# A change to a kernel

A Trainium2 kernel in raw Bass. Each change is traced through the code before it is run; then its result is given, and at the end why.

## The inputs

The reference program's inputs, by name, type and shape:

~~~text
x: float32 [8, 128, 512]
itok_B_0_23: int32 [8]
condB_coeffs: float32 [8]
L0_cond_W: float32 [512, 512]
L0_cond_b: float32 [512]
L0_cond_lora_As: float32 [32, 512, 16]
L0_cond_lora_Bs: float32 [32, 16, 512]
L0_attn_Wq: float32 [512, 4096]
L0_attn_Wk: float32 [512, 1024]
L0_attn_Wv: float32 [512, 1024]
L0_attn_Wo: float32 [4096, 512]
L0_attn_bo: float32 [512]
L0_ffn_gate_w: float32 [513, 3]
L0_ffn_gate_b: float32 [3]
L0_ffn_w1: float32 [3, 512, 512]
L0_ffn_b1: float32 [3, 512]
L0_ffn_w2: float32 [3, 512, 512]
L0_ffn_b2: float32 [3, 512]
~~~

## The kernel

This version passes the check below. Parts that the changes do not touch are left out, as marked.

~~~python
from contextlib import ExitStack
import concourse.bass as bass
from concourse import mybir
ALU = mybir.AluOpType
ACT = mybir.ActivationFunctionType
F32 = mybir.dt.float32
F32R = mybir.dt.float32r
I32 = mybir.dt.int32
AX_X = mybir.AxisListType.X
P = 128
B = 8
C = 512
KT = C // P
NG = 8
REP = 4
R = 16
LORA_SCALE = 2.0
NE = 3
VISION = int(P * 0.3)
ITEMS = NG * B
WA = C + 2 * P
HEADS = REP + 1
MASKED = -1e30
LOOP_FROM, LOOP_TO, UNROLL = 4, 56, 4
STEPS = ITEMS + 4
PREP_AT = ITEMS - 4
UNITS = [(0, 0), (1, 0), (0, 1), (1, 1), (2, 0), (2, 1)]
def live(m):
    return not isinstance(m, int) or 0 <= m < ITEMS
def reached(eng, sem, value):
    if not isinstance(value, int) or value > 0:
        eng.wait_ge(sem, value)
def tiles_in(n):
    j = 2 * (n - ITEMS - 1) if isinstance(n, int) else -1
    return (j, j + 1) if j >= 0 else ()
def steps(eng, step):
    for n in range(LOOP_FROM):
        step(n, n % UNROLL)
    with eng.Fori(LOOP_FROM // UNROLL, LOOP_TO // UNROLL, 1) as i:
        for u in range(UNROLL):
            step(i * UNROLL + u, u)
    for n in range(LOOP_TO, STEPS):
        step(n, n % UNROLL)
def adaln_attention_moe(nc, x, itok, coeffs, W, bias, lora_As, lora_Bs, Wq, Wk, Wv, Wo, bo,
                        gate_w, gate_b, w1, b1, w2, b2,
                        c_cos, c_sin, c_mask, c_ident, c_lora, c_mean, c_first, out):
    with ExitStack() as ctx:
        place = [16512]
        def sb(name, cols, dt=F32, at=None):
            start = place[0] if at is None else at
            if at is None:
                place[0] += (cols * 4 + 31) // 32 * 32
            return nc.alloc_sbuf_tensor_at(name, [P, cols], dt, offset=start)
        acc = sb("acc", B * C)
        at_wa = place[0]
        wa_hi, wa_lo = sb("wa_hi", 8 * WA, F32R), sb("wa_lo", 8 * WA, F32R)
        at_wo = place[0]
        wo_hi, wo_lo = sb("wo_hi", 8 * C, F32R), sb("wo_lo", 8 * C, F32R)
        raw_a, raw_o = sb("raw_a", 2 * WA), sb("raw_o", 2 * C)
        ident = sb("ident", P)
        coef = sb("coef", 8)
        bias_rows = sb("bias_rows", P)
        bias_col = sb("bias_col", KT + NE * KT)
        lora_pick = sb("lora_pick", B)
        mean_w = sb("mean_w", 2 * P)
        first_row = sb("first_row", P)
        gate_raw = sb("gate_raw", KT * 4)
        gate_hl = sb("gate_hl", KT * 8, F32R)
        gate_ratio, gate_bias = sb("gate_ratio", NE), sb("gate_bias", NE)
        rs = sb("rs", B)
        router = sb("router", 560)
        chosen = sb("chosen", B * NE)
        b2_bc, magnitude = sb("b2_bc", NE * C), sb("magnitude", C)
        at_hT = place[0]
        hT = sb("hT", B * C)
        hs_hi, hs_lo = sb("hs_hi", 2 * C, F32R), sb("hs_lo", 2 * C, F32R)
        rot_c, rot_s = sb("rot_c", HEADS * P), sb("rot_s", HEADS * P)
        qk, qkT = sb("qk", HEADS * P), sb("qkT", HEADS * P)
        v_hi, v_lo = sb("v_hi", 4 * P, F32R), sb("v_lo", 4 * P, F32R)
        probs = sb("probs", C)
        pT_hi, pT_lo = sb("pT_hi", C, F32R), sb("pT_lo", C, F32R)
        oT_hi, oT_lo = sb("oT_hi", C, F32R), sb("oT_lo", C, F32R)
        cos_t, sin_t = sb("cos_t", HEADS * P), sb("sin_t", HEADS * P)
        mask = sb("mask", P)
        neg_max, row_sum, row_inv = sb("neg_max", 8), sb("row_sum", 8), sb("row_inv", 8)
        at_cond = place[0]
        xT, WT = sb("xT", KT * B * P), sb("WT", KT * C)
        la_raw, la = sb("la_raw", B * KT * R), sb("la", B * KT * R)
        lb, bo_bc = sb("lb", C), sb("bo_bc", C)
        W_sb = sb("W_sb", KT * C, at=at_wa + 4 * 4 * WA)
        u_T = sb("u_T", B * P, at=at_wo + 4 * 4 * C)
        h2T_hi = sb("h2T_hi", KT * B * P, F32R, at=at_cond)
        h2T_lo = sb("h2T_lo", KT * B * P, F32R, at=at_cond + 4 * KT * B * P)
        x2, x4, low, low3, high, h2_even = (sb(name, C, at=at_hT + 4 * C * i) for i, name in
                                            enumerate(("x2", "x4", "low", "low3", "high", "h2_even")))
        h2_odd = sb("h2_odd", C, at=at_cond + 8 * KT * B * P)
        h2_of = lambda r: h2_odd if r % 2 else h2_even
        late = [at_hT + 4 * C * 6]
        def sb_late(name, cols, dt=F32):
            late[0] += cols * 4
            assert late[0] <= at_cond
            return sb(name, cols, dt, at=late[0] - cols * 4)
        a_f = sb_late("a_f", 2 * C)
        a_hl = [(sb_late(f"a_hi{i}", KT * C, F32R), sb_late(f"a_lo{i}", KT * C, F32R)) for i in range(2)]
        assert max(place[0], at_cond + 8 * KT * B * P + 4 * C) <= nc.sbuf_usable_end
        psum = ctx.enter_context(nc.psum_tensor("psum", [P, 8 * 512], F32))
        def bank(i, lo=0, hi=512):
            return psum[:, i * 512 + lo:i * 512 + hi]
        Q_BANK, KV_BANK, T_BANK, H2_BANK, S_BANK, PT_BANK, PV_BANK, Y_BANK = range(8)
        DOWN_BANKS = (S_BANK, PT_BANK, T_BANK, H2_BANK)
        KT_AT = 2 * P
        def sem(name):
            return ctx.enter_context(nc.semaphore(name))
        s_x, s_W, s_const, s_lora, s_idx = ([sem("s_x0"), sem("s_x1")], sem("s_W"),
                                            sem("s_const"), sem("s_lora"), sem("s_idx"))
        s_issue, s_b2, s_bias, s_la = sem("s_issue"), sem("s_b2"), sem("s_bias"), sem("s_la")
        s_raw_a = [sem("s_raw_a0"), sem("s_raw_a1")]
        s_raw_o = [sem("s_raw_o0"), sem("s_raw_o1")]
        s_wa_hi, s_wa_lo, s_wo_hi, s_wo_lo = sem("s_wa_hi"), sem("s_wa_lo"), sem("s_wo_hi"), sem("s_wo_lo")
        s_tr, s_tr_act, s_tr_dve = sem("s_tr"), sem("s_tr_act"), sem("s_tr_dve")
        s_u, s_uT, s_cond, s_hT, s_acc0 = sem("s_u"), sem("s_uT"), sem("s_cond"), sem("s_hT"), sem("s_acc0")
        s_prep0, s_gate = sem("s_prep0"), sem("s_gate")
        s_hs_hi, s_hs_lo, s_qkv, s_v_hi, s_v_lo = (sem("s_hs_hi"), sem("s_hs_lo"), sem("s_qkv"),
                                                   sem("s_v_hi"), sem("s_v_lo"))
        s_rot, s_qk, s_T, s_qkT, s_S = sem("s_rot"), sem("s_qk"), sem("s_T"), sem("s_qkT"), sem("s_S")
        s_masked, s_max, s_exp, s_inv, s_probs = (sem("s_masked"), sem("s_max"), sem("s_exp"),
                                                   sem("s_inv"), sem("s_probs"))
        s_PT, s_pT_hi, s_pT_lo = sem("s_PT"), sem("s_pT_hi"), sem("s_pT_lo")
        s_PV, s_oT_hi, s_oT_lo = sem("s_PV"), sem("s_oT_hi"), sem("s_oT_lo")
        s_Y, s_acc = sem("s_Y"), sem("s_acc")
        s_x2, s_x4, s_lin, s_low, s_poly, s_abs = (sem("s_x2"), sem("s_x4"), sem("s_lin"), sem("s_low"),
                                                   sem("s_poly"), sem("s_abs"))
        s_h2T, s_h2_hi, s_h2_lo, s_logit = sem("s_h2T"), sem("s_h2_hi"), sem("s_h2_lo"), sem("s_logit")
        s_gmax, s_gexp, s_rank, s_pick, s_link = (sem("s_gmax"), sem("s_gexp"), sem("s_rank"),
                                                  sem("s_pick"), sem("s_link"))
        s_up, s_act, s_a_hi, s_a_lo, s_down, s_moe = (sem("s_up"), sem("s_act"), sem("s_a_hi"),
                                                      sem("s_a_lo"), sem("s_down"), sem("s_moe"))
        s_out = sem("s_out")
        s_link_pool = sem("s_link_pool")
        N_CONST = 13
        EXPERT0 = 4 * NG
        def load_a(eng, c, slot):
            reached(eng, s_wa_lo, c - 1)
            eng.sem_inc(s_issue, 1)
            to = raw_a[:, slot * WA:(slot + 1) * WA]
            if isinstance(c, int) and c >= EXPERT0:
                e, k = divmod(c - EXPERT0, KT)
                eng.dma_start(to[:, 0:C], w1[e, k * P:(k + 1) * P, :]).then_inc(s_raw_a[slot], 48)
                return
            rows, g = bass.ds((c & 3) * P, P), (c >> 2) & 7
            eng.dma_start(to[:, 0:C], Wq[rows, bass.ds(g * C, C)]).then_inc(s_raw_a[slot], 16)
            eng.dma_start(to[:, C:C + P], Wk[rows, bass.ds(g * P, P)]).then_inc(s_raw_a[slot], 16)
            eng.dma_start(to[:, C + P:WA], Wv[rows, bass.ds(g * P, P)]).then_inc(s_raw_a[slot], 16)
        def load_o(eng, c, slot):
            reached(eng, s_wo_lo, c - 1)
            eng.sem_inc(s_issue, 1)
            if isinstance(c, int) and c >= EXPERT0:
                e, k = divmod(c - EXPERT0, KT)
                src = w2[e, k * P:(k + 1) * P, :]
            else:
                src = Wo[bass.ds(c * P, P), :]
            eng.dma_start(raw_o[:, slot * C:(slot + 1) * C], src).then_inc(s_raw_o[slot], 16)
        def a_cols(c):
            return C if isinstance(c, int) and c >= EXPERT0 else WA
        def split_a_hi(c, slot):
            n = a_cols(c)
            nc.scalar.wait_ge(s_raw_a[slot], 24 * (c - slot) + 48)
            nc.scalar.copy(wa_hi[:, bass.ds((c & 7) * WA, n)],
                           raw_a[:, slot * WA:slot * WA + n]).then_inc(s_wa_hi, 1)
        def split_o_hi(c, slot):
            nc.scalar.wait_ge(s_raw_o[slot], 8 * (c - slot) + 16)
            nc.scalar.copy(wo_hi[:, bass.ds((c & 7) * C, C)],
                           raw_o[:, slot * C:(slot + 1) * C]).then_inc(s_wo_hi, 1)
        def split_a_lo(c, slot):
            n = a_cols(c)
            nc.gpsimd.wait_ge(s_wa_hi, c + 1)
            at = bass.ds((c & 7) * WA, n)
            nc.gpsimd.tensor_tensor(wa_lo[:, at], raw_a[:, slot * WA:slot * WA + n],
                                    wa_hi[:, at].bitcast(F32), ALU.subtract).then_inc(s_wa_lo, 1)
        def split_o_lo(c, slot):
            nc.gpsimd.wait_ge(s_wo_hi, c + 1)
            at = bass.ds((c & 7) * C, C)
            nc.gpsimd.tensor_tensor(wo_lo[:, at], raw_o[:, slot * C:(slot + 1) * C],
                                    wo_hi[:, at].bitcast(F32), ALU.subtract).then_inc(s_wo_lo, 1)
        def chunk_a(n):
            return (n >> 1) + 4
        def chunk_o(n):
            return ((n - 3) >> 1) + 4
        hT_v = hT[:].rearrange("p (b k t) -> p b k t", b=B, k=KT)
        xT_v = xT[:].rearrange("p (k b t) -> p k b t", k=KT, b=B)
        x_v = acc[:].rearrange("p (b k c) -> p b c k", b=B, k=P)
        W_v = W_sb[:].rearrange("p (o i c) -> p o c i", o=KT, c=KT)
        la_raw_v = la_raw[:].rearrange("p (b c r) -> p c b r", b=B, c=KT)
        swap = psum[:, 0:HEADS * P].rearrange("p (m two) -> p m two", two=2)[:, :, ::-1]
        PIECES = [(o, half) for half in range(2) for o in range(KT)]
        h2T_v = [t[:].rearrange("p (k b t) -> p k b t", k=KT, b=B) for t in (h2T_hi, h2T_lo)]
        cols = [0]
        def vec(n):
            cols[0] += n
            return router[:, cols[0] - n:cols[0]]
# ... lines 201 to 209 left out
        def over_e(v):
            return v.unsqueeze(2).to_broadcast([P, B, NE])
        def over_b(v):
            return v.unsqueeze(1).to_broadcast([P, B, NE])
        block = ctx.enter_context(nc.Block())
        @block.sync
        def _(sp):
# ... lines 217 to 230 left out
            def step(n, u):
                if isinstance(n, int) and n >= ITEMS:
                    load_a(sp, EXPERT0 + 4 + n - ITEMS, n % 2)
                elif u % 2 == 0:
                    load_a(sp, chunk_a(n), u // 2)
                if u % 2 == 1 and (not isinstance(n, int) or n >= 3):
                    load_o(sp, chunk_o(n), 1 - u // 2)
# ... lines 238 to 241 left out
            for r in range(B):
                sp.wait_ge(s_moe, 16 + r + 1)
                sp.dma_start(out[r], acc[:, r * C:(r + 1) * C]).then_inc(s_out, 16)
            sp.wait_ge(s_out, 16 * B)
        @block.scalar
        def _(act):
            act.dma_start(W_sb[:].rearrange("p (o i) -> p o i", o=KT),
                          W.rearrange("(o p) i -> p o i", p=P)).then_inc(s_W, 16)
            for to, src in (
# ... lines 251 to 256 left out
                    (bo_bc[:], bo.partition_broadcast(P))):
                act.dma_start(to, src).then_inc(s_const, 16)
            for j in range(0, 12, 2):
                act.wait_ge(s_tr, j + 1)
                if j < 8:
                    act.copy(xT_v[:, :, j, :], bank(j).rearrange("p (k t) -> p k t", k=KT)).then_inc(s_tr_act, 1)
                else:
                    act.copy(WT[:, (j - 8) * C:(j - 7) * C], bank(j - 8)).then_inc(s_tr_act, 1)
            for c in range(4):
# ... lines 266 to 269 left out
            act.wait_ge(s_bias, 2)
            for j, (o, half) in enumerate(PIECES):
                act.wait_ge(s_cond, j + 1)
                act.activation(hT_v[:, 4 * half:4 * half + 4, o, :],
                               bank((2 + j) % 8).rearrange("p (b t) -> p b t", b=4),
                               ACT.Identity, bias=bias_col[:, o:o + 1]).then_inc(s_hT, 1)
            def stage_h(m, u):
                reached(act, s_qkv, m - 1)
                if isinstance(m, int) and m == 0:
                    act.wait_ge(s_hT, len(PIECES))
                act.copy(hs_hi[:, u % 2 * C:(u % 2 + 1) * C], hT[:, bass.ds((m & 7) * C, C)]).then_inc(s_hs_hi, 1)
            stage_h(0, 0)
            def step(n, u):
                if live(n - 3):
                    act.wait_ge(s_PV, n - 2)
                    reached(act, s_Y, n - 3)
                    act.copy(oT_hi[:], bank(PV_BANK)).then_inc(s_oT_hi, 1)
                if live(n - 1):
                    act.wait_ge(s_T, n)
                    reached(act, s_S, n - 1)
                    act.copy(qkT[:, 0:C], bank(T_BANK))
                    act.copy(qkT[:, C:], bank(KV_BANK, KT_AT, KT_AT + P)).then_inc(s_qkT, 1)
                if isinstance(n, int) and PREP_AT + 1 < n:
                    h2T_evacuate(n - PREP_AT - 2)
                if live(n + 1):
                    stage_h(n + 1, u + 1)
                if isinstance(n, int) and n >= ITEMS:
                    split_a_hi(EXPERT0 + 4 + n - ITEMS, n % 2)
                elif u % 2 == 0:
                    split_a_hi(chunk_a(n), u // 2)
                if isinstance(n, int) and n == STEPS - 1:
                    act.wait_ge(s_Y, ITEMS)
                if u % 2 == 1 and (not isinstance(n, int) or n >= 3):
                    split_o_hi(chunk_o(n), 1 - u // 2)
                if live(n):
                    act.wait_ge(s_qkv, n + 1)
                    reached(act, s_PV, n - 3)
                    act.copy(v_hi[:, u * P:(u + 1) * P], bank(KV_BANK, P, 2 * P)).then_inc(s_v_hi, 1)
                if live(n - 2):
                    act.wait_ge(s_PT, n - 1)
                    reached(act, s_PV, n - 2)
                    act.copy(pT_hi[:], bank(PT_BANK)).then_inc(s_pT_hi, 1)
                if isinstance(n, int) and PREP_AT <= n:
                    terms(n - PREP_AT)
                if live(n - 1):
                    act.wait_ge(s_max, n)
                    q = (u + 1) % 2
                    for r in range(REP):
                        col = q * REP + r
                        ins = act.activation(probs[:, r * P:(r + 1) * P], probs[:, r * P:(r + 1) * P], ACT.Exp,
                                             bias=neg_max[:, col:col + 1], accum_out=row_sum[:, col:col + 1])
                    ins.then_inc(s_exp, 1)
                for j in tiles_in(n - 1):
                    expert(j)
            def terms(r):
                row = acc[:, r * C:(r + 1) * C]
                def linear(to, i):
                    return act.activation(to[:], row, ACT.Identity, scale=coef[:, i + 1:i + 2], bias=coef[:, i:i + 1])
                act.wait_ge(s_acc, ITEMS - B + r + 1)
                reached(act, s_poly, r)
                act.wait_ge(s_hs_lo, PREP_AT + 2)
                act.activation(x2[:], row, ACT.Square).then_inc(s_x2, 1)
                linear(low, 0)
                linear(low3, 2).then_inc(s_lin, 1)
                act.wait_ge(s_x2, r + 1)
                act.activation(x4[:], x2[:], ACT.Square)
                linear(high, 4).then_inc(s_x4, 1)
            def h2T_evacuate(r):
                act.wait_ge(s_h2T, r + 1)
                act.copy(h2T_v[0][:, :, r, :], bank(H2_BANK).rearrange("p (k t) -> p k t", k=KT)).then_inc(s_h2_hi, 1)
                act.activation(magnitude[:], h2_of(r)[:], ACT.Abs, accum_out=rs[:, r:r + 1]).then_inc(s_abs, 1)
            def expert(j):
                e, f = UNITS[j // 4][0], j % 4
                act.wait_ge(s_up, j + 1)
                reached(act, s_a_hi, j - 1)
                reached(act, s_a_lo, j - 1)
                func = (ACT.Tanh, ACT.Gelu, ACT.Silu)[e]
                act.activation(a_f[:, j % 2 * C:(j % 2 + 1) * C], bank(j % 2), func,
                               bias=bias_col[:, KT + e * KT + f:KT + e * KT + f + 1]).then_inc(s_act, 1)
            steps(act, step)
            h2T_evacuate(6)
            expert(4)
# ... lines 352 to 369 left out
        def _(dve):
            links = [0]
            def link(ins):
                links[0] += 1
                ins.then_inc(s_link, 1)
                dve.wait_ge(s_link, links[0])
            dve.memset(gate_raw[:], 0.0).then_inc(s_prep0, 1)
            for j in range(1, 12, 2):
                dve.wait_ge(s_tr, j + 1)
                if j < 8:
                    dve.tensor_copy(xT_v[:, :, j, :],
                                    bank(j).rearrange("p (k t) -> p k t", k=KT)).then_inc(s_tr_dve, 1)
                else:
                    dve.tensor_copy(WT[:, (j - 8) * C:(j - 7) * C], bank(j - 8)).then_inc(s_tr_dve, 1)
            dve.wait_ge(s_lora, 16 * 2 * B)
            dve.tensor_copy(la[:].rearrange("p (c b r) -> p c b r", c=KT, b=B), la_raw_v).then_inc(s_la, 1)
            for half in range(2):
                dve.wait_ge(s_u, half + 1)
                dve.tensor_tensor(u_T[:, half * C:(half + 1) * C].rearrange("p (b t) -> p b t", b=4),
                                  bank(half).rearrange("p (b t) -> p b t", b=4),
                                  lora_pick[:, 4 * half:4 * half + 4].unsqueeze(2).to_broadcast([P, 4, P]),
                                  ALU.mult).then_inc(s_uT, 1)
            dve.wait_ge(s_bias, 1)
            dve.tensor_copy(bias_col[:], bank(2, 0, KT + NE * KT)).then_inc(s_bias, 1)
            dve.wait_ge(s_gate, 16)
            gate_hl_v = gate_hl[:].rearrange("p (k s n) -> p k s n", k=KT, s=2)
            gate_v = gate_raw[:].rearrange("p (k n) -> p k n", k=KT)
            link(dve.tensor_copy(gate_hl_v[:, :, 0, :], gate_v))
            dve.tensor_tensor(gate_hl_v[:, :, 1, :], gate_v, gate_hl_v[:, :, 0, :].bitcast(F32), ALU.subtract)
            def stage_h(m, u):
                dve.wait_ge(s_hs_hi, m + 1)
                dve.tensor_tensor(hs_lo[:, u % 2 * C:(u % 2 + 1) * C], hT[:, bass.ds((m & 7) * C, C)],
                                  hs_hi[:, u % 2 * C:(u % 2 + 1) * C].bitcast(F32), ALU.subtract).then_inc(s_hs_lo, 1)
            stage_h(0, 0)
            def step(n, u):
                if live(n - 4):
                    dve.wait_ge(s_Y, n - 3)
                    if isinstance(n, int) and n == 4:
                        dve.wait_ge(s_acc0, 1)
                    row = acc[:, bass.ds(((n - 4) & 7) * C, C)]
                    dve.tensor_tensor(row, bank(Y_BANK), row, ALU.add).then_inc(s_acc, 1)
                if live(n - 2):
                    q = u % 2
                    dve.wait_ge(s_exp, n - 1)
                    reached(dve, s_probs, n - 3)
                    dve.reciprocal(row_inv[:, q * REP:(q + 1) * REP], row_sum[:, q * REP:(q + 1) * REP]).then_inc(s_inv, 1)
                if live(n - 3):
                    dve.wait_ge(s_oT_hi, n - 2)
                    dve.tensor_tensor(oT_lo[:], bank(PV_BANK), oT_hi[:].bitcast(F32), ALU.subtract).then_inc(s_oT_lo, 1)
                if isinstance(n, int) and PREP_AT + 1 < n:
                    h2T_evacuate(n - PREP_AT - 2)
                if live(n + 1):
                    stage_h(n + 1, u + 1)
                if isinstance(n, int) and PREP_AT < n:
                    polynomial(n - PREP_AT - 1)
                if live(n):
                    dve.wait_ge(s_v_hi, n + 1)
                    dve.tensor_tensor(v_lo[:, u * P:(u + 1) * P], bank(KV_BANK, P, 2 * P),
                                      v_hi[:, u * P:(u + 1) * P].bitcast(F32), ALU.subtract).then_inc(s_v_lo, 1)
                    reached(dve, s_qk, n)
                    dve.tensor_tensor(rot_c[:], psum[:, 0:HEADS * P], cos_t[:], ALU.mult)
                    dve.tensor_tensor(rot_s[:].rearrange("p (m two) -> p m two", two=2), swap,
                                      sin_t[:].rearrange("p (m two) -> p m two", two=2), ALU.mult).then_inc(s_rot, 1)
                if live(n - 2):
                    dve.wait_ge(s_pT_hi, n - 1)
                    dve.tensor_tensor(pT_lo[:], bank(PT_BANK), pT_hi[:].bitcast(F32), ALU.subtract).then_inc(s_pT_lo, 1)
                if live(n - 1):
                    q = (u + 1) % 2
                    dve.wait_ge(s_S, n)
                    reached(dve, s_PT, n - 1)
                    scores = probs[:].rearrange("p (r s) -> p r s", r=REP)
                    dve.tensor_tensor(scores, bank(S_BANK).rearrange("p (r s) -> p r s", r=REP),
                                      mask[:].unsqueeze(1).to_broadcast([P, REP, P]), ALU.add).then_inc(s_masked, 1)
                    dve.wait_ge(s_masked, n)
                    reached(dve, s_exp, n - 2)
                    dve.tensor_reduce(neg_max[:, q * REP:(q + 1) * REP], scores, AX_X, ALU.max,
                                      negate=True).then_inc(s_max, 1)
                for j in tiles_in(n - 1):
                    expert_hi(j)
            def polynomial(r):
                h2 = h2_of(r)
                dve.wait_ge(s_acc, ITEMS - B + r + 1)
                reached(dve, s_h2T, r - 1)
                reached(dve, s_abs, r - 1)
                link(dve.tensor_scalar(h2[:], acc[:, r * C:(r + 1) * C], coef[:, 7:8], coef[:, 6:7], ALU.mult, ALU.add))
                dve.wait_ge(s_x4, r + 1)
                link(dve.tensor_tensor(h2[:], h2[:], x2[:], ALU.mult))
                link(dve.tensor_tensor(h2[:], h2[:], high[:], ALU.add))
                link(dve.tensor_tensor(h2[:], h2[:], x4[:], ALU.mult))
                dve.wait_ge(s_low, r + 1)
                dve.tensor_tensor(h2[:], h2[:], low[:], ALU.add).then_inc(s_poly, 1)
            def h2T_evacuate(r):
                dve.wait_ge(s_h2_hi, r + 1)
                dve.tensor_tensor(h2T_v[1][:, :, r, :], bank(H2_BANK).rearrange("p (k t) -> p k t", k=KT),
                                  h2T_v[0][:, :, r, :].bitcast(F32), ALU.subtract).then_inc(s_h2_lo, 1)
            def expert_hi(j):
                dve.wait_ge(s_act, j + 1)
                reached(dve, s_down, 4 * (j // 4 - 1))
                dve.tensor_copy(a_hl[j // 4 % 2][0][:, j % 4 * C:(j % 4 + 1) * C], a_f[:, j % 2 * C:(j % 2 + 1) * C]).then_inc(s_a_hi, 1)
            def route():
                tt = lambda to, a, b_, op: link(dve.tensor_tensor(to, a, b_, op))
                dve.wait_ge(s_logit, 1)
                logit = bank(PV_BANK, 0, 8 * B).rearrange("p (b s n) -> p b s n", b=B, s=2)
                link(dve.tensor_copy(g_log, logit[:, :, 0, 0:NE]))
                tt(g_log, logit[:, :, 1, 0:NE], g_log, ALU.add)
                link(dve.tensor_copy(g_stat, bank(Y_BANK, 0, 2 * B)))
                link(dve.tensor_scalar(g_vis, g_stat[:, B:2 * B], 1e-8, None, ALU.add))
                link(dve.reciprocal(g_vis, g_vis))
                tt(g_ratio, g_stat[:, 0:B], g_vis, ALU.mult)
                tt(g_t3, over_e(g_ratio), over_b(gate_ratio[:]), ALU.mult)
                tt(g_log, g_log, g_t3, ALU.add)
                tt(g_log, g_log, over_b(gate_bias[:]), ALU.add)
                link(dve.tensor_reduce(g_m, g_log, AX_X, ALU.max))
                dve.tensor_tensor(g_sub3, g_log, over_e(g_m), ALU.subtract).then_inc(s_gmax, 1)
                dve.wait_ge(s_gexp, 1)
                link(dve.tensor_reduce(g_den, g_exp3, AX_X, ALU.add))
                link(dve.reciprocal(g_den, g_den))
                tt(g_prob, g_exp3, over_e(g_den), ALU.mult)
                p0, p1, p2 = (g_prob[:, :, e] for e in range(NE))
                dve.tensor_tensor(g_a01, p0, p1, ALU.is_ge)
                dve.tensor_tensor(g_a02, p0, p2, ALU.is_ge)
                dve.tensor_tensor(g_a12, p1, p2, ALU.is_ge)
                link(dve.tensor_reduce(g_top, g_prob, AX_X, ALU.max))
                tt(g_a, p0, p1, ALU.max)
                tt(g_i, p0, p1, ALU.min)
                tt(g_j, g_a, p2, ALU.min)
                tt(g_snd, g_i, g_j, ALU.max)
                for to, a in ((g_n01, g_a01), (g_n02, g_a02), (g_n12, g_a12)):
                    link(dve.tensor_scalar(to, a, -1.0, 1.0, ALU.mult, ALU.add))
                for e, (f0, f1, l0, l1) in enumerate(((g_a01, g_a02, g_n01, g_n02), (g_n01, g_a12, g_a01, g_n12),
                                                      (g_n02, g_n12, g_a02, g_a12))):
                    dve.tensor_tensor(g_rank[:, 0, :, e], f0, f1, ALU.mult)
                    link(dve.tensor_tensor(g_t3[:, :, e], l0, l1, ALU.mult))
                tt(g_t3, g_t3, g_rank[:, 0], ALU.add)
                dve.tensor_scalar(g_rank[:, 1], g_t3, -1.0, 1.0, ALU.mult, ALU.add).then_inc(s_rank, 1)
                tt(g_den, g_top, g_snd, ALU.add)
                link(dve.tensor_scalar(g_den, g_den, 1e-8, None, ALU.add))
                link(dve.reciprocal(g_den, g_den))
                tt(g_top, g_top, g_den, ALU.mult)
                tt(g_snd, g_snd, g_den, ALU.mult)
                dve.wait_ge(s_pick, 1)
                picked = bank(Y_BANK, 64, 64 + 2 * B * NE).rearrange("p (i b e) -> p i b e", i=2, e=NE)
                tt(g_t3, picked[:, 0], over_e(g_top), ALU.mult)
                tt(g_u3, picked[:, 1], over_e(g_snd), ALU.mult)
                tt(chosen_v, g_t3, g_u3, ALU.add)
            def add_bias(j):
                e, r = UNITS[j // 4][0], 4 * UNITS[j // 4][1] + j % 4
                row = acc[:, r * C:(r + 1) * C]
                link(dve.scalar_tensor_tensor(out=row, in0=b2_bc[:, e * C:(e + 1) * C],
                                              scalar=chosen[:, r * NE + e:r * NE + e + 1], in1=row,
                                              op0=ALU.mult, op1=ALU.add))
            def add_expert(j):
                e, r = UNITS[j // 4][0], 4 * UNITS[j // 4][1] + j % 4
                row = acc[:, r * C:(r + 1) * C]
                dve.wait_ge(s_down, j + 1)
                dve.scalar_tensor_tensor(out=row, in0=bank(DOWN_BANKS[j % 4]),
                                         scalar=chosen[:, r * NE + e:r * NE + e + 1], in1=row,
                                         op0=ALU.mult, op1=ALU.add).then_inc(s_moe, 1)
                dve.wait_ge(s_moe, j + 1)
            steps(dve, step)
            h2T_evacuate(6)
            polynomial(7)
            expert_hi(4)
            expert_hi(5)
            expert_hi(6)
            h2T_evacuate(7)
            expert_hi(7)
            route()
            dve.wait_ge(s_b2, 16)
            for i in range(6):
                for t in range(4):
                    add_bias(4 * i + t)
                    add_expert(4 * i + t)
                if i < 4:
                    for t in range(4):
                        expert_hi(4 * (i + 2) + t)
        @block.gpsimd
        def _(pool):
            pool.wait_ge(s_prep0, 1)
            pool.dma_start(gate_raw[:].rearrange("p (k n) -> p k n", k=KT)[:, :, 0:NE],
                           gate_w[0:C].rearrange("(k p) n -> p k n", p=P)).then_inc(s_gate, 16)
            pool.dma_start(b2_bc[:], b2.rearrange("e c -> (e c)").partition_broadcast(P)).then_inc(s_b2, 16)
            for c in range(4):
                split_a_lo(c, c % 2)
            pool.wait_ge(s_const, 16 * N_CONST)
            pool.wait_ge(s_tr, 8)
            acc_v = acc[:].rearrange("p (b c) -> p b c", b=B)
            pool.tensor_tensor(acc_v, acc_v, bo_bc[:].unsqueeze(1).to_broadcast([P, B, C]), ALU.add).then_inc(s_acc0, 1)
            for c in range(4):
                split_o_lo(c, c % 2)
            def step(n, u):
                if live(n - 2):
                    q = u % 2
                    pool.wait_ge(s_inv, n - 1)
                    v = probs[:].rearrange("p (r s) -> p r s", r=REP)
                    pool.tensor_tensor(v, v, row_inv[:, q * REP:(q + 1) * REP].unsqueeze(2).to_broadcast([P, REP, P]),
                                       ALU.mult).then_inc(s_probs, 1)
                if isinstance(n, int) and n >= ITEMS:
                    split_a_lo(EXPERT0 + 4 + n - ITEMS, n % 2)
                elif u % 2 == 0:
                    split_a_lo(chunk_a(n), u // 2)
                if u % 2 == 1 and (not isinstance(n, int) or n >= 3):
                    split_o_lo(chunk_o(n), 1 - u // 2)
                if live(n):
                    pool.wait_ge(s_rot, n + 1)
                    reached(pool, s_T, n)
                    pool.tensor_tensor(qk[:], rot_c[:], rot_s[:], ALU.add).then_inc(s_qk, 1)
                for j in tiles_in(n - 1):
                    expert_lo(j)
                if isinstance(n, int) and PREP_AT <= n:
                    r = n - PREP_AT
                    pool.wait_ge(s_lin, r + 1)
                    pool.tensor_tensor(low3[:], low3[:], x2[:], ALU.mult).then_inc(s_link_pool, 1)
                    pool.wait_ge(s_link_pool, r + 1)
                    pool.tensor_tensor(low[:], low[:], low3[:], ALU.add).then_inc(s_low, 1)
            def expert_lo(j):
                pool.wait_ge(s_a_hi, j + 1)
                a_hi, a_lo = a_hl[j // 4 % 2]
                at = slice(j % 4 * C, (j % 4 + 1) * C)
                pool.tensor_tensor(a_lo[:, at], a_f[:, j % 2 * C:(j % 2 + 1) * C],
                                   a_hi[:, at].bitcast(F32), ALU.subtract).then_inc(s_a_lo, 1)
            steps(pool, step)
            expert_lo(4)
            expert_lo(5)
            split_o_lo(EXPERT0 + 5, 1)
            expert_lo(6)
            expert_lo(7)
            split_o_lo(EXPERT0 + 6, 0)
            split_o_lo(EXPERT0 + 7, 1)
            for j in range(8, 24):
# ... lines 600 to 605 left out
        def _(pe):
            def three(to, pairs, first=True, last=True):
                for i, (s_h, s_l, m_h, m_l) in enumerate(pairs):
                    pe.matmul(to, s_h, m_h, start=first and i == 0, stop=False)
                    pe.matmul(to, s_h, m_l, start=False, stop=False)
                    ins = pe.matmul(to, s_l, m_h, start=False, stop=last and i == len(pairs) - 1)
                return ins
            pe.wait_ge(s_const, 16 * N_CONST)
            for j in range(12):
# ... lines 615 to 618 left out
                if j >= 8:
                    pe.wait_ge(s_tr_dve if j % 2 else s_tr_act, (j - 8) // 2 + 1)
                for k in range(4):
                    src = x_v[:, j, k, :] if j < 8 else W_v[:, k, j - 8, :]
                    ins = pe.transpose(bank(j % 8, k * P, (k + 1) * P), src, ident[:])
                ins.then_inc(s_tr, 1)
# ... lines 625 to 628 left out
            for half in range(2):
# ... lines 630 to 632 left out
                ins.then_inc(s_u, 1)
            n_bias = KT + NE * KT
            pe.transpose(bank(2, 0, n_bias), bias_rows[0:n_bias, :], ident[0:n_bias, 0:n_bias]).then_inc(s_bias, 1)
            pe.wait_ge(s_bias, 2)
            for j, (o, half) in enumerate(PIECES):
                for k in range(KT):
                    pe.matmul(bank((2 + j) % 8), WT[:, k * C + o * P:k * C + (o + 1) * P],
                              xT[:, k * B * P + half * C:k * B * P + (half + 1) * C],
                              start=(k == 0), stop=False)
                pe.wait_ge(s_uT, 2 if j >= 6 else half + 1)
                pe.matmul(bank((2 + j) % 8), lb[:, o * P:(o + 1) * P], u_T[:, half * C:(half + 1) * C],
                          start=False, stop=True).then_inc(s_cond, 1)
            def transposes(m, u):
                pe.wait_ge(s_qk, m + 1)
                for r in range(HEADS):
                    to = bank(T_BANK, r * P, (r + 1) * P) if r < REP else bank(KV_BANK, KT_AT, KT_AT + P)
                    ins = pe.transpose(to, qk[:, r * P:(r + 1) * P], ident[:])
                ins.then_inc(s_T, 1)
            def project(n, u):
                pe.wait_ge(s_hs_lo, n + 1)
                pe.wait_ge(s_wa_lo, (n >> 3) * 4 + 4)
                q = u % 2 * C
                half = ((n >> 3) & 1) * (4 * WA)
                h = [(hs_hi[:, q + k * P:q + (k + 1) * P], hs_lo[:, q + k * P:q + (k + 1) * P]) for k in range(KT)]
                three(bank(Q_BANK), [(*h[k], wa_hi[:, bass.ds(half + k * WA, C)], wa_lo[:, bass.ds(half + k * WA, C)])
                                     for k in range(KT)])
                reached(pe, s_qkT, n)
                three(bank(KV_BANK, 0, 2 * P),
                      [(*h[k], wa_hi[:, bass.ds(half + k * WA + C, 2 * P)],
                        wa_lo[:, bass.ds(half + k * WA + C, 2 * P)]) for k in range(KT)]).then_inc(s_qkv, 1)
            def probs_transposes(m):
                pe.wait_ge(s_probs, m + 1)
                reached(pe, s_pT_lo, m)
                for r in range(REP):
                    ins = pe.transpose(bank(PT_BANK, r * P, (r + 1) * P), probs[:, r * P:(r + 1) * P], ident[:])
                ins.then_inc(s_PT, 1)
            def scores(m):
                pe.wait_ge(s_qkT, m + 1)
                reached(pe, s_masked, m)
                for r in range(REP):
                    ins = pe.matmul(bank(S_BANK, r * P, (r + 1) * P), qkT[:, r * P:(r + 1) * P],
                                    qkT[:, C:C + P], start=True, stop=True)
                ins.then_inc(s_S, 1)
            def output(m):
                pe.wait_ge(s_oT_lo, m + 1)
                pe.wait_ge(s_wo_lo, (m >> 3) * 4 + 4)
                reached(pe, s_acc, m)
                half = ((m >> 3) & 1) * (4 * C)
                three(bank(Y_BANK), [(oT_hi[:, r * P:(r + 1) * P], oT_lo[:, r * P:(r + 1) * P],
                                      wo_hi[:, bass.ds(half + r * C, C)], wo_lo[:, bass.ds(half + r * C, C)])
                                     for r in range(REP)]).then_inc(s_Y, 1)
            def values(m, u):
                pe.wait_ge(s_pT_lo, m + 1)
                reached(pe, s_oT_lo, m)
                v = slice(u % 4 * P, (u % 4 + 1) * P)
                three(bank(PV_BANK), [(v_hi[:, v], v_lo[:, v], pT_hi[:], pT_lo[:])]).then_inc(s_PV, 1)
            def h2_transposes(r):
                h2 = h2_of(r)
                pe.wait_ge(s_poly, r + 1)
                reached(pe, s_h2_lo, r)
                for k in range(KT):
                    ins = pe.transpose(bank(H2_BANK, k * P, (k + 1) * P), h2[:, k * P:(k + 1) * P], ident[:])
                ins.then_inc(s_h2T, 1)
            def step(n, u):
                if live(n - 1):
# ... lines 698 to 712 left out
            def up(j):
                (e, half), f = UNITS[j // 4], j % 4
                pe.wait_ge(s_h2_lo, 4 * half + 4)
                pe.wait_ge(s_wa_lo, EXPERT0 + 4 * e + 4)
                reached(pe, s_act, j - 1)
                w = [(e % 2 * 4 + k) * WA + f * P for k in range(KT)]
                h = [k * B * P + half * C for k in range(KT)]
                three(bank(j % 2), [(wa_hi[:, w[k]:w[k] + P], wa_lo[:, w[k]:w[k] + P],
                                     h2T_hi[:, h[k]:h[k] + C], h2T_lo[:, h[k]:h[k] + C])
                                    for k in range(KT)]).then_inc(s_up, 1)
            def down(j):
                i, t = j // 4, j % 4
                e = UNITS[i][0]
                pe.wait_ge(s_a_lo, 4 * i + 4)
                pe.wait_ge(s_wo_lo, EXPERT0 + 4 * e + 4)
                reached(pe, s_moe, j - 3)
                a_hi, a_lo = a_hl[i % 2]
                a = [f * C + t * P for f in range(KT)]
                w = [(e % 2 * 4 + f) * C for f in range(KT)]
                three(bank(DOWN_BANKS[j % 4]), [(a_hi[:, a[f]:a[f] + P], a_lo[:, a[f]:a[f] + P],
                                              wo_hi[:, w[f]:w[f] + C], wo_lo[:, w[f]:w[f] + C])
                                             for f in range(KT)]).then_inc(s_down, 1)
# ... lines 735 to 739 left out
            for r in range(B):
                to = bank(PV_BANK, 8 * r, 8 * r + 8)
                for k in range(KT):
                    at = slice(k * B * P + r * P, k * B * P + (r + 1) * P)
                    pe.matmul(to, h2T_hi[:, at], gate_hl[:, 8 * k:8 * k + 8], start=(k == 0), stop=False)
                    pe.matmul(to, h2T_lo[:, at], gate_hl[:, 8 * k:8 * k + 8], start=False, stop=(k == KT - 1))
            pe.wait_ge(s_abs, B)
            pe.matmul(bank(Y_BANK, 0, B), mean_w[:, 0:P], rs[:], start=True, stop=True)
            pe.matmul(bank(Y_BANK, B, 2 * B), mean_w[:, P:2 * P], rs[:], start=True, stop=True).then_inc(s_logit, 1)
            down(0)
            down(1)
            pe.wait_ge(s_rank, 1)
            pe.matmul(bank(Y_BANK, 64, 64 + 2 * B * NE), first_row[:], g_ranks, start=True, stop=True).then_inc(s_pick, 1)
            for i in range(6):
                for t in range(2 if i == 0 else 0, 4):
# ... lines 755 to 758 left out
_INS = ['x', 'itok_B_0_23', 'condB_coeffs', 'L0_cond_W', 'L0_cond_b', 'L0_cond_lora_As', 'L0_cond_lora_Bs',
# ... lines 760 to 765 left out
    scale = np.float32(P ** -0.5)
# ... lines 767 to 780 left out
def kernel(**inputs):
    import numpy as np
    import concourse.bacc as bacc
    from concourse.bass_utils import run_bass_kernel_spmd
    nc = bacc.Bacc("TRN2", target_bir_lowering=False, num_devices=1)
    arrays = {f"in_{name}": np.ascontiguousarray(inputs[name]) for name in _INS} | constants()
    args = [nc.dram_tensor(name, a.shape, mybir.dt.from_np(a.dtype), kind="ExternalInput").ap()
            for name, a in arrays.items()]
    out = nc.dram_tensor("out", (B, P, C), F32, kind="ExternalOutput").ap()
    adaln_attention_moe(nc, *args, out)
    r = run_bass_kernel_spmd(nc, [arrays], core_ids=[0])
    return r.results[0]["out"]
~~~

## The check

Each version is built for the chip and then run in the instruction-level simulator with its race detector on. The run must end, and the outputs must be finite and agree with the reference within bounds. A version can fail by a data race, a semaphore race, a deadlock, NaN or inf, wrong values, a read of memory that it has not written, or a refusal by the build. The simulator fills memory that was never written with NaN and refuses most reads of bytes that still belong to an earlier tile.

## Change 1, to the kernel above

~~~diff
--- before.py
+++ after.py
@@ -68,9 +68,10 @@
         gate_hl = sb("gate_hl", KT * 8, F32R)
         gate_ratio, gate_bias = sb("gate_ratio", NE), sb("gate_bias", NE)
         rs = sb("rs", B)
+        magnitude = sb("magnitude", C, at=place[0])
         router = sb("router", 560)
         chosen = sb("chosen", B * NE)
-        b2_bc, magnitude = sb("b2_bc", NE * C), sb("magnitude", C)
+        b2_bc = sb("b2_bc", NE * C)
         at_hT = place[0]
         hT = sb("hT", B * C)
         hs_hi, hs_lo = sb("hs_hi", 2 * C, F32R), sb("hs_lo", 2 * C, F32R)
@@ -91,10 +92,10 @@
         u_T = sb("u_T", B * P, at=at_wo + 4 * 4 * C)
         h2T_hi = sb("h2T_hi", KT * B * P, F32R, at=at_cond)
         h2T_lo = sb("h2T_lo", KT * B * P, F32R, at=at_cond + 4 * KT * B * P)
-        x2, x4, low, low3, high, h2_even = (sb(name, C, at=at_hT + 4 * C * i) for i, name in
-                                            enumerate(("x2", "x4", "low", "low3", "high", "h2_even")))
-        h2_odd = sb("h2_odd", C, at=at_cond + 8 * KT * B * P)
-        h2_of = lambda r: h2_odd if r % 2 else h2_even
+        square, even, low = ([sb(f"{name}{q}", C, at=at_hT + 4 * C * (2 * i + q)) for q in range(2)]
+                             for i, name in enumerate(("square", "even", "low")))
+        h2 = [sb(f"h2_{q}", C, at=at_cond + 8 * KT * B * P + 4 * C * q) for q in range(2)]
+        h2_of = lambda r: h2[r % 2]
         late = [at_hT + 4 * C * 6]
         def sb_late(name, cols, dt=F32):
             late[0] += cols * 4
@@ -102,7 +103,7 @@
             return sb(name, cols, dt, at=late[0] - cols * 4)
         a_f = sb_late("a_f", 2 * C)
         a_hl = [(sb_late(f"a_hi{i}", KT * C, F32R), sb_late(f"a_lo{i}", KT * C, F32R)) for i in range(2)]
-        assert max(place[0], at_cond + 8 * KT * B * P + 4 * C) <= nc.sbuf_usable_end
+        assert max(place[0], at_cond + 8 * KT * B * P + 8 * C) <= nc.sbuf_usable_end
         psum = ctx.enter_context(nc.psum_tensor("psum", [P, 8 * 512], F32))
         def bank(i, lo=0, hi=512):
             return psum[:, i * 512 + lo:i * 512 + hi]
@@ -128,7 +129,7 @@
         s_PT, s_pT_hi, s_pT_lo = sem("s_PT"), sem("s_pT_hi"), sem("s_pT_lo")
         s_PV, s_oT_hi, s_oT_lo = sem("s_PV"), sem("s_oT_hi"), sem("s_oT_lo")
         s_Y, s_acc = sem("s_Y"), sem("s_acc")
-        s_x2, s_x4, s_lin, s_low, s_poly, s_abs = (sem("s_x2"), sem("s_x4"), sem("s_lin"), sem("s_low"),
+        s_square, s_quad, s_even, s_poly, s_abs = (sem("s_square"), sem("s_quad"), sem("s_even"),
                                                    sem("s_poly"), sem("s_abs"))
         s_h2T, s_h2_hi, s_h2_lo, s_logit = sem("s_h2T"), sem("s_h2_hi"), sem("s_h2_lo"), sem("s_logit")
         s_gmax, s_gexp, s_rank, s_pick, s_link = (sem("s_gmax"), sem("s_gexp"), sem("s_rank"),
@@ -322,18 +323,17 @@
                 for j in tiles_in(n - 1):
                     expert(j)
             def terms(r):
-                row = acc[:, r * C:(r + 1) * C]
-                def linear(to, i):
-                    return act.activation(to[:], row, ACT.Identity, scale=coef[:, i + 1:i + 2], bias=coef[:, i:i + 1])
+                q = r % 2
                 act.wait_ge(s_acc, ITEMS - B + r + 1)
-                reached(act, s_poly, r)
+                reached(act, s_poly, r - 1)
                 act.wait_ge(s_hs_lo, PREP_AT + 2)
-                act.activation(x2[:], row, ACT.Square).then_inc(s_x2, 1)
-                linear(low, 0)
-                linear(low3, 2).then_inc(s_lin, 1)
-                act.wait_ge(s_x2, r + 1)
-                act.activation(x4[:], x2[:], ACT.Square)
-                linear(high, 4).then_inc(s_x4, 1)
+                act.activation(square[q][:], acc[:, r * C:(r + 1) * C], ACT.Square).then_inc(s_square, 1)
+                reached(act, s_h2T, r - 1)
+                reached(act, s_abs, r - 1)
+                act.wait_ge(s_square, r + 1)
+                for to, i in ((h2_of(r), 5), (even[q], 4), (low[q], 0)):
+                    act.activation(to[:], square[q][:], ACT.Identity,
+                                   scale=coef[:, i + 2:i + 3], bias=coef[:, i:i + 1]).then_inc(s_quad, 1)
             def h2T_evacuate(r):
                 act.wait_ge(s_h2T, r + 1)
                 act.copy(h2T_v[0][:, :, r, :], bank(H2_BANK).rearrange("p (k t) -> p k t", k=KT)).then_inc(s_h2_hi, 1)
@@ -408,20 +408,18 @@
                         dve.wait_ge(s_acc0, 1)
                     row = acc[:, bass.ds(((n - 4) & 7) * C, C)]
                     dve.tensor_tensor(row, bank(Y_BANK), row, ALU.add).then_inc(s_acc, 1)
+                if live(n - 3):
+                    dve.wait_ge(s_oT_hi, n - 2)
+                    dve.tensor_tensor(oT_lo[:], bank(PV_BANK), oT_hi[:].bitcast(F32), ALU.subtract).then_inc(s_oT_lo, 1)
                 if live(n - 2):
                     q = u % 2
                     dve.wait_ge(s_exp, n - 1)
                     reached(dve, s_probs, n - 3)
                     dve.reciprocal(row_inv[:, q * REP:(q + 1) * REP], row_sum[:, q * REP:(q + 1) * REP]).then_inc(s_inv, 1)
-                if live(n - 3):
-                    dve.wait_ge(s_oT_hi, n - 2)
-                    dve.tensor_tensor(oT_lo[:], bank(PV_BANK), oT_hi[:].bitcast(F32), ALU.subtract).then_inc(s_oT_lo, 1)
                 if isinstance(n, int) and PREP_AT + 1 < n:
                     h2T_evacuate(n - PREP_AT - 2)
                 if live(n + 1):
                     stage_h(n + 1, u + 1)
-                if isinstance(n, int) and PREP_AT < n:
-                    polynomial(n - PREP_AT - 1)
                 if live(n):
                     dve.wait_ge(s_v_hi, n + 1)
                     dve.tensor_tensor(v_lo[:, u * P:(u + 1) * P], bank(KV_BANK, P, 2 * P),
@@ -444,20 +442,20 @@
                     reached(dve, s_exp, n - 2)
                     dve.tensor_reduce(neg_max[:, q * REP:(q + 1) * REP], scores, AX_X, ALU.max,
                                       negate=True).then_inc(s_max, 1)
+                if isinstance(n, int) and PREP_AT <= n:
+                    polynomial(n - PREP_AT)
                 for j in tiles_in(n - 1):
                     expert_hi(j)
             def polynomial(r):
-                h2 = h2_of(r)
-                dve.wait_ge(s_acc, ITEMS - B + r + 1)
-                reached(dve, s_h2T, r - 1)
-                reached(dve, s_abs, r - 1)
-                link(dve.tensor_scalar(h2[:], acc[:, r * C:(r + 1) * C], coef[:, 7:8], coef[:, 6:7], ALU.mult, ALU.add))
-                dve.wait_ge(s_x4, r + 1)
-                link(dve.tensor_tensor(h2[:], h2[:], x2[:], ALU.mult))
-                link(dve.tensor_tensor(h2[:], h2[:], high[:], ALU.add))
-                link(dve.tensor_tensor(h2[:], h2[:], x4[:], ALU.mult))
-                dve.wait_ge(s_low, r + 1)
-                dve.tensor_tensor(h2[:], h2[:], low[:], ALU.add).then_inc(s_poly, 1)
+                q, to = r % 2, h2_of(r)[:]
+                dve.wait_ge(s_quad, 3 * r + 1)
+                link(dve.tensor_tensor(to, to, square[q][:], ALU.mult))
+                link(dve.scalar_tensor_tensor(out=to, in0=to, scalar=coef[:, 3:4], in1=square[q][:],
+                                              op0=ALU.add, op1=ALU.mult))
+                link(dve.scalar_tensor_tensor(out=to, in0=to, scalar=coef[:, 1:2], in1=acc[:, r * C:(r + 1) * C],
+                                              op0=ALU.add, op1=ALU.mult))
+                dve.wait_ge(s_even, r + 1)
+                dve.tensor_tensor(to, to, even[q][:], ALU.add).then_inc(s_poly, 1)
             def h2T_evacuate(r):
                 dve.wait_ge(s_h2_hi, r + 1)
                 dve.tensor_tensor(h2T_v[1][:, :, r, :], bank(H2_BANK).rearrange("p (k t) -> p k t", k=KT),
@@ -528,7 +526,6 @@
                 dve.wait_ge(s_moe, j + 1)
             steps(dve, step)
             h2T_evacuate(6)
-            polynomial(7)
             expert_hi(4)
             expert_hi(5)
             expert_hi(6)
@@ -574,14 +571,17 @@
                     pool.wait_ge(s_rot, n + 1)
                     reached(pool, s_T, n)
                     pool.tensor_tensor(qk[:], rot_c[:], rot_s[:], ALU.add).then_inc(s_qk, 1)
+                if isinstance(n, int) and PREP_AT <= n:
+                    r = n - PREP_AT
+                    to, y = even[r % 2][:], square[r % 2][:]
+                    pool.wait_ge(s_quad, 3 * r + 3)
+                    pool.tensor_tensor(to, to, y, ALU.mult).then_inc(s_link_pool, 1)
+                    pool.wait_ge(s_link_pool, 2 * r + 1)
+                    pool.tensor_tensor(to, to, y, ALU.mult).then_inc(s_link_pool, 1)
+                    pool.wait_ge(s_link_pool, 2 * r + 2)
+                    pool.tensor_tensor(to, to, low[r % 2][:], ALU.add).then_inc(s_even, 1)
                 for j in tiles_in(n - 1):
                     expert_lo(j)
-                if isinstance(n, int) and PREP_AT <= n:
-                    r = n - PREP_AT
-                    pool.wait_ge(s_lin, r + 1)
-                    pool.tensor_tensor(low3[:], low3[:], x2[:], ALU.mult).then_inc(s_link_pool, 1)
-                    pool.wait_ge(s_link_pool, r + 1)
-                    pool.tensor_tensor(low[:], low[:], low3[:], ALU.add).then_inc(s_low, 1)
             def expert_lo(j):
                 pool.wait_ge(s_a_hi, j + 1)
                 a_hi, a_lo = a_hl[j // 4 % 2]
~~~

### Trace

1. The hunks in order.
- Allocation: `magnitude` now sits at `place[0]`, on top of `router`. `b2_bc` stands alone.
- `square`, `even` and `low` become pairs on hT rows 0 to 5. `h2` becomes a pair after `h2T_lo`.
- The space assert ends in `8 * C`.
- Semaphores: `s_x2, s_x4, s_lin, s_low` go; `s_square, s_quad, s_even` come.
- ACT `terms` is rewritten.
- DVE: the `oT_lo` block moves above the reciprocal. `polynomial(n - PREP_AT)` runs at the end of the step. Its body is rewritten, and the tail call `polynomial(7)` is dropped.
- Pool: the polynomial block moves above `expert_lo` and has three operations.

2. Space. `magnitude` no longer advances `place`, so `at_cond` drops by 2048 bytes. The cond area is xT 16384 + WT 8192 + la_raw 2048 + la 2048 + lb 2048 + bo_bc 2048 = 32768 bytes, which equals `8 * KT * B * P`. The old end was old at_cond + 32768 + 2048. The new end is (old at_cond − 2048) + 32768 + 4096, the same address. `sb_late` shifts together with `at_cond`, so its assert is unchanged.

3. Does `magnitude` (2048 bytes) meet live `router` data (2240 bytes)? Its only writer shown is the ACT Abs, which increments `s_abs`. The DVE part is printed in full: every router write is inside `route()`, behind `dve.wait_ge(s_logit, 1)`. PE signals `s_logit` after `pe.wait_ge(s_abs, B)`, so all eight Abs writes are complete by then. ACT's exponent write follows `s_gmax`. `magnitude` itself is never read. The `vec` definitions are left out, but they only slice `router`. The overlap is separated in time.

4. Are hT rows 0 to 5 free at `terms(0)`? The ACT line `act.wait_ge(s_hs_lo, PREP_AT + 2)` waits for 62, so items 0 to 61 have been read by DVE, and by ACT before that. Item 61 is row 5, the place of `low[1]`. Items 62 and 63 are rows 6 and 7, untouched by these pairs. DVE gives the 62nd increment in step 60 at `stage_h(61)`, ahead of `polynomial(0)`, so this wait does not circle back. `h2[0]` and `h2[1]` start beyond the cond area and overlap nothing printed.

5. Algebra, with y = x². ACT writes h2 = c7·y + c5 (i=5, scale `coef[:, 7:8]`), even = c6·y + c4, low = c2·y + c0. DVE computes h2·y, then (h2 + c3)·y, then (h2 + c1)·x, giving c7x⁷ + c5x⁵ + c3x³ + c1x. Pool computes even·y·y + low, giving c6x⁶ + c4x⁴ + c2x² + c0. The old form was ((c7x+c6)x² + c5x+c4)x⁴ + c1x+c0 + (c3x+c2)x², the same polynomial. The values differ by rounding only.

6. Read-after-write through the new counts. `s_quad` rises by three per r, all on ACT, which the Trainium skill's tensor engine page calls strict FIFO. For r=0 DVE waits for 1 (h2 written) and Pool for 3 (low written). For r=3 these are 10 and 12; for r=7 they are 22 and 24, the last value. `square` is waited for with `s_square >= r + 1` before ACT reads it, and DVE and Pool inherit that. Pool's `s_link_pool` gives 2r+1 and 2r+2, each waited for before the next Pool operation, with 16 as the last. DVE waits `s_even >= r + 1` before reading `even`. Each intermediate DVE operation goes through `link`. The removed DVE wait on `s_acc` is replaced by ACT's wait for 57+r ahead of its `s_quad` increments; that covers the DVE write of item 56+r, row r.

7. Overwrites. `terms(2)` writes pair 0 again. `reached(act, s_poly, r - 1)` waits for 1: `polynomial(0)` is complete, and it had waited for `s_even >= 1`, so Pool's reads of square, even and low are over too. For h2[0], `s_h2T >= 1` covers the PE transposes and `s_abs >= 1` the Abs read. For r=7 the three waits are 6, 6, 6, naming r=5, the last user of pair 1. For r=1 the values are 0 and the buffers are fresh apart from step 4.

8. Operand legality. `scalar_tensor_tensor` takes three SBUF operands starting at partition 0 with a `[P, 1]` scalar. Pool's operands are all SBUF. The activations use pointer scale and bias with indices at most 7 of 8 columns. `coef` reaches DVE through PE's `s_const` wait and `s_tr`. Five semaphore names meet five values. The enclosing `h2` list is only shadowed locally in `h2_transposes`.

9. Can `polynomial(r)` at the end of DVE step n=60+r block on work that needs DVE step n+1? It needs `terms(r)` in ACT step n, placed before ACT's Exp. ACT's `h2T_evacuate(r-2)` comes earlier in that step, needing PE transposes of r-2. DVE's own `h2T_evacuate(r-2)` in the same step already needs those transposes. Pool's step n needs `s_inv` and `s_rot` from DVE step n, both before the polynomial, and `split_a_lo`, fed by ACT before `terms`. At n=66 and 67, `expert_hi` and `expert_lo` follow the polynomial pieces, while ACT's `expert` follows `terms`. At n=67 ACT's `s_Y >= 64` needs `oT_lo(63)` and `s_acc >= 63`, both from DVE step 66. `polynomial(6)` before step 67 needs only `terms(6)` and Pool, so no ring forms. `polynomial(7)` finds `s_acc = 64` from the start of step 67, so the tail call is not missed.

10. Does `oT_lo` before the reciprocal close a ring? Step n: `oT_lo(n-3)` needs ACT's `oT_hi`, hence values(n-3) on PE. The reciprocal leads through Pool to `probs_transposes(n-2)`. A hang needs PE to issue `probs_transposes(n-2)` before values(n-3). The body of PE's `step` is left out. Printed waits bound it: the KV part of `project(n)` waits for `s_qkT >= n`, and ACT issues that copy after `act.wait_ge(s_PV, n - 2)`, so values(n-3) precedes that part of project(n). ACT also needs `s_Y >= n - 3`, output(n-4), which DVE already awaited before the reciprocal. A `probs_transposes(n-2)` ahead of project(n) is not excluded by printed lines, but none of them points to it. For n=2 the block is not live; n=3 needs values(0), fed by `pT_lo(0)` of DVE step 2. At n=66, the last, it needs values(63), fed in step 65. No ring is shown.

11. Weighing. Data order, counts, space and algebra all close. The riskiest new access is ACT's rewrite of `square[q]`, `even[q]` and `low[q]`, closed by `reached(act, s_poly, r - 1)` together with DVE's `dve.wait_ge(s_even, r + 1)`. The remaining doubt is the unseen PE order in step 10. The forecast is that the version passes.

Verdict before the run: it passes the check (chance of passing: 88 in 100).

### Result

The version passed the check.

## Why change 1 passed

A near version deadlocked:

~~~text
DeadlockException: Deadlock detected!
simulate(): machine quiescent with 25 timeline(s) still parked — deadlock:
  core 0 I-1132: parked on SemWait { wait: SyncWait { sync_type: semaphore, id: 150, ant_name: Some("s_acc"), wait_mode: sem_ge_imm, wait_value: Some(64), wait_reg: None }, receive_overhead_ns: 4 }
  core 0 I-1800: parked on SemWait { wait: SyncWait { sync_type: semaphore, id: 153, ant_name: Some("s_even"), wait_mode: sem_ge_imm, wait_value: Some(7), wait_reg: None }, receive_overhead_ns: 7 }
[cut]
~~~

From that version to this one:

~~~diff
--- before.py
+++ after.py
@@ -572,6 +572,4 @@
                     reached(pool, s_T, n)
                     pool.tensor_tensor(qk[:], rot_c[:], rot_s[:], ALU.add).then_inc(s_qk, 1)
-                for j in tiles_in(n - 1):
-                    expert_lo(j)
                 if isinstance(n, int) and PREP_AT <= n:
                     r = n - PREP_AT
@@ -583,4 +581,6 @@
                     pool.wait_ge(s_link_pool, 2 * r + 2)
                     pool.tensor_tensor(to, to, low[r % 2][:], ALU.add).then_inc(s_even, 1)
+                for j in tiles_in(n - 1):
+                    expert_lo(j)
             def expert_lo(j):
                 pool.wait_ge(s_a_hi, j + 1)
~~~

The tightest place is Pool's order in the late steps: the polynomial block stands before `for j in tiles_in(n - 1): expert_lo(j)`. DVE now runs `polynomial(n - PREP_AT)` and only then `expert_hi(j)`.

In step 66, `tiles_in(65)` gives tiles 0 and 1. `polynomial(6)` waits `dve.wait_ge(s_even, r + 1)`, that is 7. Pool meets that by `tensor_tensor(to, to, low[r % 2][:], ALU.add).then_inc(s_even, 1)`, before `expert_lo(0)` asks for `s_a_hi` at 1. DVE then reaches `expert_hi(0)`.

The near version put `expert_lo` first. Pool waited there for `s_a_hi` at 1, which only `expert_hi(0)` gives. DVE stood ahead of that call at `s_even` at 7, which Pool gives only after `expert_lo`. The message shows I-1800 parked on `s_even` at 7, the wait of `polynomial(6)`. I-1132, parked on `s_acc` at 64, is likely ACT in `terms(7)`: the 64th increment comes from DVE step 67, never reached. Pool's own wait is not in the printed part of the message.

The rule comes from the code: each engine's stream waits in program order, so crossed waits on two engines form a ring. Steps 60 to 65 could not show it, since `tiles_in(n - 1)` is empty there.

On a chip. No chip run of this version is shown, and a pass in the simulator leaves that open.

The trace in hindsight. The forecast was right. Step 9 decided it: "At n=66 and 67, `expert_hi` and `expert_lo` follow the polynomial pieces". That is the order on which the result turns, though the step did not spell out the ring that the reverse order makes, and step 11 named the buffer rewrite as the riskiest access instead.

Recounted: 62 for `s_hs_lo`; 22 and 24 for `s_quad`; 16 for `s_link_pool`; 6 for the three reuse waits of `terms(7)`; 32768 bytes in the cond area.

Step 10 rested on PE's left-out `step`; the pass settles in the simulator that moving `oT_lo` closes no ring. Steps 3 and 8 leaned lightly on left-out lines, for the `router` views and the load of `coef`.

To carry over. When work on one engine moves ahead of a hand-off and now waits for a second engine, check that the second engine gives that increment before it waits for the hand-off. Try it in the first step where both pieces are live, here step 66.
